# A change to a kernel

A Trainium2 kernel in raw Bass. Each change is traced through the code before it is run; then its result is given, and at the end why.

## The inputs

From the reference program:

~~~python
kernel_name = 'mk_gps_d1_gnn_r8_a2d5f0'
~~~

The reference program's inputs, by name, type and shape:

~~~text
x: float32 [1250, 512]
src: int32 [20000]
dst: int32 [20000]
L0_gnn_W1: float32 [512, 512]
L0_gnn_b1: float32 [512]
L0_gnn_W2: float32 [512, 512]
L0_gnn_b2: float32 [512]
L0_mix_Wq: float32 [512, 512]
L0_mix_Wk: float32 [512, 512]
L0_mix_Wv: float32 [512, 512]
L0_mix_W1: float32 [512, 512]
L0_mix_W2: float32 [512, 512]
L0_ffn_gate_weight: float32 [1, 512, 8]
L0_ffn_experts: float32 [8, 512, 512]
~~~

## The kernel

This version passes the check below. Parts that the changes do not touch are left out, as marked.

~~~python
from contextlib import ExitStack
import numpy as np
import concourse.bass as bass
from concourse import mybir
ALU = mybir.AluOpType
ACT = mybir.ActivationFunctionType
F32 = mybir.dt.float32
F32R = mybir.dt.float32r
BF16 = mybir.dt.bfloat16
F16 = mybir.dt.float16
I32 = mybir.dt.int32
U32 = mybir.dt.uint32
I8 = mybir.dt.int8
AX = mybir.AxisListType.X
N, D, E = 1250, 512, 20000
NE, TOPK = 8, 1250 // 8
TT = 125
NT = N // TT
C = D // 128
ET = 125
NE_T = E // ET
UN = 3
DB = 98
NB = -(-N // DB)
NPAD = NB * DB
SPANS = [(0, 4), (4, 8), (8, NB)]
EXACT = 4096.0
LN_EPS, CLIP_EPS, SINKHORN = 1e-5, 1e-6, 8
SLOT = TOPK // 2
NS = NE * 2
SHIFTS = [27, 23, 19, 15, 11, 7, 3, 0]
KB = 1024
BEHIND = ([[("context", 2 * b), ("context", 2 * b + 1)] for b in range(5)]
# ... lines 34 to 37 left out
    def use(name, banks, *read_by):
        k = turn.get(banks, 0)
        turn[banks] = k + 1
        b = banks[k % len(banks)]
        uses[name] = (b, filled[b] + 1, readers[b])
        filled[b] += 1
        readers[b] = list(read_by)
# ... lines 45 to 103 left out
def gps_block(nc, x_in, src_t, dst_t, dst_in, gW1T, gb1, gW2T, gb2, WqT, WkT, Wv, mW1, mW2T,
              gate_w, experts, out):
    plan = psum_plan()
    scratch = nc.dram_tensor("scratch", [N, 2 * D], F32).ap()
    with ExitStack() as ctx:
        base = nc.sbuf_base + (-nc.sbuf_base) % 32
        def at(name, shape, dt, off):
            return nc.alloc_sbuf_tensor_at(name, shape, dt, offset=base + int(off))
        areas = {"a": [int(162.5 * KB), 168 * KB], "b": [204 * KB, int(207.8 * KB)],
                 "c": [148 * KB, 160 * KB]}
        def small(name, shape, dt, area):
            size = int(np.prod(shape[1:])) * mybir.dt.size(dt)
            off = areas[area][0]
            areas[area][0] += size + (-size) % 32
            assert areas[area][0] <= areas[area][1], (name, areas[area])
            return at(name, shape, dt, off)
        def sem(name):
            return ctx.enter_context(nc.semaphore(name))
        X = at("X", [128, NT, D], F32, 0)
        XNH = at("XNH", [128, NT, D], F32R, 20 * KB)
        XNL = at("XNL", [128, NT, D], F32R, 40 * KB)
        H1H = at("H1H", [128, NT, D], F32R, 20 * KB)
        H1L = at("H1L", [128, NT, D], F32R, 40 * KB)
        XTH = at("XTH", [128, C, N], F32R, 60 * KB)
        XTL = at("XTL", [128, C, N], F32R, 80 * KB)
        EH = at("EH", [128, 4, D], F32R, 60 * KB)
        EL = at("EL", [128, 4, D], F32R, 68 * KB)
        TH = at("TH", [128, C, D], F32R, 60 * KB)
        TL = at("TL", [128, C, D], F32R, 68 * KB)
        QTH = at("QTH", [128, 2, C, TT + 3], F32R, 60 * KB)
        QTL = at("QTL", [128, 2, C, TT + 3], F32R, 64 * KB)
        VPH = at("VPH", [128, C, D], F32R, 76 * KB)
        VPL = at("VPL", [128, C, D], F32R, 84 * KB)
        HOT_S = at("HOT_S", [128, UN, N], BF16, 92 * KB)
        HOT_D = at("HOT_D", [128, UN, DB], BF16, 99.375 * KB)
        ZH = at("ZH", [128, C, N], F32R, 60 * KB)
        ZL = at("ZL", [128, C, N], F32R, 80 * KB)
        WKH = at("WKH", [128, C, D], F32R, 100 * KB)
        WKL = at("WKL", [128, C, D], F32R, 108 * KB)
        W1H = at("W1H", [128, C, D], F32R, 100 * KB)
        W1L = at("W1L", [128, C, D], F32R, 108 * KB)
        WVH = at("WVH", [128, C, D], F32R, 100 * KB)
        WVL = at("WVL", [128, C, D], F32R, 108 * KB)
        WQH = at("WQH", [128, C, D], F32R, 116 * KB)
        WQL = at("WQL", [128, C, D], F32R, 124 * KB)
        MPH = at("MPH", [128, C, D], F32R, 116 * KB)
        MPL = at("MPL", [128, C, D], F32R, 124 * KB)
        XF = at("XF", [128, NT, D], F32, 132 * KB)
        K = at("K", [128, NT, D], F32, 132 * KB)
        RAW_C = at("RAW_C", [128, C, D], F32, 152 * KB)
        AT = at("AT", [128, NB, NT, DB], F32R, 100 * KB)
        AL = at("AL", [128, NB, NT, DB], I8, 150 * KB)
        RAW_A = at("RAW_A", [128, C, D], F32, 168 * KB)
        RAW_B = at("RAW_B", [128, C, D], F32, 176 * KB)
        KMAX = at("KMAX", [128, D], F32, 186 * KB)
        Q = at("Q", [128, NT, D], F32, 168 * KB)
        W2H = at("W2H", [128, C, D], F32R, 188 * KB)
        W2L = at("W2L", [128, C, D], F32R, 196 * KB)
        CPH = at("CPH", [128, C, D], F32R, 188 * KB)
        CPL = at("CPL", [128, C, D], F32R, 196 * KB)
        DROW = at("DROW", [128, 2, ET], I32, 40 * KB)
        EDGE = at("EDGE", [128, 2, NE_T], I32, 41 * KB)
# ... lines 166 to 173 left out
        AC = at("AC", [128, 2, 5, DB], F32R, 184 * KB)
# ... lines 175 to 179 left out
        Y = at("Y", [128, NT, D], F32, 100 * KB)
        YT = at("YT", [128, 2, C, TT + 3], F32, 144 * KB)
        YX = at("YX", [128, 12, 2, D], F32, 60 * KB)
        FTH = at("FTH", [128, 2, C, SLOT + 2], F32R, 112 * KB)
        FTL = at("FTL", [128, 2, C, SLOT + 2], F32R, 115 * KB)
        FO = at("FO", [128, 4, D], F32, 52 * KB)
        WEH = [at(f"WEH{s}", [128, C, D], F32R, o * KB) for s, o in enumerate((20, 36, 120))]
        WEL = [at(f"WEL{s}", [128, C, D], F32R, (o + 8) * KB) for s, o in enumerate((20, 36, 120))]
        RAW_E = at("RAW_E", [128, C, D], F32, 136 * KB)
        GREP = at("GREP", [128, NT, 128], F32, 168 * KB)
        GT = at("GT", [128, N], F32, 173 * KB)
        RANK = at("RANK", [128, N], F32, 178 * KB)
        M_GT = at("M_GT", [128, N], BF16, 183 * KB)
        M_EQ = at("M_EQ", [128, N], BF16, 185.5 * KB)
        M_TIE = at("M_TIE", [128, N], BF16, 188 * KB)
        M_SEL = at("M_SEL", [128, N], BF16, 190.5 * KB)
        ROUTE = at("ROUTE", [128, NT, NS * SLOT], BF16, 168 * KB)
        ident = small("ident", [128, 128], F32, "a")
        ones = small("ones", [128, 128], F32, "a")
        tri = small("tri", [128, 128], F32, "a")
        iota = small("iota", [128, NPAD], F16, "a")
        srcf = small("srcf", [128, NE_T + UN], F32, "a")
        ndst = small("ndst", [128, NE_T + UN], F32, "a")
        diag = small("diag", [128, C, 128], F32, "b")
        ESUM = at("ESUM", [128, D], F32, 204 * KB)
        bias = at("bias", [128, D], F32, 204 * KB)
        stat = small("stat", [128, NT, 6], F32, "b")
        mv = small("mv", [128, NT, 2], F32, "b")
        rstd = small("rstd", [128, 4, NT], F32, "b")
        rmax = small("rmax", [128, NT], F32, "b")
        rsum = small("rsum", [128, 2, NT], F32, "b")
        kmt = small("kmt", [128, C], F32, "b")
        krs = small("krs", [128, 2, C], F32, "b")
        degs = small("degs", [128, NT], F32, "b")
        onesr = small("onesr", [128, 2], F32R, "b")
        odeg = small("odeg", [128, 2, NB], F32, "b")
        many = small("many", [128, 2], F32, "b")
        flag = small("flag", [128, 1], I32, "b")
        tab = small("tab", [128, 2, NB + 2], I32, "b")
        zero = small("zero", [128, TT + 3], BF16, "b")
        gw = small("gw", [128, C, NE], F32, "c")
# ... lines 221 to 238 left out
        tokv = small("tokv", [128, 3, NS], F32, "c")
        idx = small("idx", [128, 2, NS], I32, "c")
        PS = [ctx.enter_context(nc.psum_tensor(f"ps{b}", [128, 512], F32)) for b in range(8)]
        def view(name, chunks=C):
            return PS[plan[name][0]].rearrange("p (c t) -> p c t", c=chunks)
        full = [sem(f"bank_full{b}") for b in range(8)]
        ld_x = [sem(f"ld_x{n}") for n in range(5)]
        loads = {n: sem(f"ld_{n}") for n in ("edges", "w1", "w2", "wk", "wq", "wv", "b1", "b2", "g1",
                                             "g2", "gate", "exp")}
        done = {n: sem(n) for n in (
            "consts rconsts w_hi w_lo el_split dve_chain pool_chain var_ready sqrt_ready xf_ready xnh_ready "
            "xnl_ready xth_ready xtl_ready grp_ready blen_ready tab_ready mph_ready mpl_ready "
            "far_step k_stored kmax_step diag_ready rmax_ready q_exp q_ready k_shift k_exp eh_ready el_ready "
            "esum_ready krs_ready e_used xm_added vph_ready vpl_ready th_ready tl_ready cph_ready "
            "cpl_ready zero_ready adj_full adj_hi adj_lo qth_ready qtl_ready qp_added flag_in "
            "flag_ready zh_ready zl_ready ac_ready ac_used degrow_ready deg_ready t_ready h1h_ready "
            "h1l_ready x_final y_ready var2_ready sqrt2_ready yt_ready yt_used p_ready grep_ready "
            "gt_ready ind_ready prefix_ready msel_ready rowtot_ready route_ready idx_ready st_scratch "
            "st_out fth_ready ftl_ready fo_ready").split()}
        gathered = [sem(f"gathered{j}") for j in range(NS)]
        scattered = [sem(f"scattered{s}") for s in range(4)]
        hot_src = [sem(f"hot_src{s}") for s in range(UN)]
        hot_dst = [sem(f"hot_dst{s}") for s in range(UN)]
        hot_used = [sem(f"hot_used{s}") for s in range(UN)]
        splits = [(RAW_A, WKH, WKL, "wk"), (RAW_B, WQH, WQL, "wq"), (RAW_C, W2H, W2L, "w2"),
                  (RAW_C, W1H, W1L, "w1"), (RAW_C, WVH, WVL, "wv"), (RAW_G1, G1H, G1L, "g1"),
                  (RAW_G2, G2H, G2L, "g2")]
        NW = len(splits)
        order = {s[3]: n + 1 for n, s in enumerate(splits)}
        def reads(eng, name):
            eng.wait_ge(full[plan[name][0]], plan[name][1])
        block = ctx.enter_context(nc.Block())
        @block.sync
        def _(sp):
            def rows(w):
                return w.rearrange("(c p) f -> p c f", p=128)
            def tiles(a, i, n=1):
                return a[TT * i:TT * (i + n), :].rearrange("(i p) f -> p i f", p=TT)
            for n in range(5):
                sp.dma_start(X[0:TT, 2 * n:2 * n + 2, :], tiles(x_in, 2 * n, 2)).then_inc(ld_x[n], 16)
            sp.dma_start(DROW[0:NE_T // 2], dst_in).then_inc(loads["edges"], 16)
            sp.dma_start(EDGE[0:ET, 0, :], src_t).then_inc(loads["edges"], 16)
            sp.dma_start(EDGE[0:ET, 1, :], dst_t).then_inc(loads["edges"], 16)
            sp.dma_start(RAW_A[:], rows(WkT)).then_inc(loads["wk"], 16)
            sp.dma_start(RAW_B[:], rows(WqT)).then_inc(loads["wq"], 16)
# ... lines 284 to 289 left out
            sp.dma_start(RAW_G1[:], rows(gW1T)).then_inc(loads["g1"], 16)
            sp.dma_start(bias[0:TT, :], gb1.rearrange("(a f) -> a f", a=1).broadcast_to([TT, D])).then_inc(loads["b1"], 16)
            reads(sp, f"h{NT - 1}")
            sp.dma_start(RAW_G2[:], rows(gW2T)).then_inc(loads["g2"], 16)
            sp.wait_ge(done["t_ready"], NT)
            sp.dma_start(bias[0:TT, :], gb2.rearrange("(a f) -> a f", a=1).broadcast_to([TT, D])).then_inc(loads["b2"], 16)
            reads(sp, f"z2_2_{C - 1}")
            sp.dma_start(gw[:], rows(gate_w[0])).then_inc(loads["gate"], 16)
# ... lines 298 to 319 left out
        def _(pool):
            count = [0]
            def link(ins):
                count[0] += 1
                ins.then_inc(done["pool_chain"], 1)
                pool.wait_ge(done["pool_chain"], count[0])
            link(nc.gpsimd.memset(ones[:], 1.0))
            link(nc.gpsimd.affine_select(out=ident[:], in_=ones[:], pattern=[[-1, 128]], compare_op=ALU.is_equal,
                                         fill=0.0, base=0, channel_multiplier=1))
            link(nc.gpsimd.affine_select(out=tri[:], in_=ones[:], pattern=[[1, 128]], compare_op=ALU.is_gt,
                                         fill=0.0, base=0, channel_multiplier=-1))
            for n, (step, base) in enumerate(((1, 1), (-1, NE_T))):
                link(nc.gpsimd.iota(gio[:, n, :].rearrange("p (h g) -> p h g", h=2), [[step, 2], [2 * step, NE_T // 2]],
                                    base=base, channel_multiplier=0, allow_small_or_imprecise_dtypes=True))
            link(nc.gpsimd.iota(gio[:, 2, :], [[UN, NE_T]], base=0, channel_multiplier=0,
                                allow_small_or_imprecise_dtypes=True))
            link(nc.gpsimd.iota(blk[:, 0:1], [[0, 1]], base=0, channel_multiplier=DB,
                                allow_small_or_imprecise_dtypes=True))
            link(nc.gpsimd.iota(blk[:, 1:2], [[0, 1]], base=DB - 1, channel_multiplier=DB,
                                allow_small_or_imprecise_dtypes=True))
            nc.gpsimd.iota(iota[:], [[1, NPAD]], base=0, channel_multiplier=0,
                           allow_small_or_imprecise_dtypes=True).then_inc(done["consts"], 1)
            def split_lo(n, raw, hi, lo):
                pool.wait_ge(done["w_hi"], n)
                nc.gpsimd.tensor_tensor(lo[:], raw[:], hi[:].bitcast(F32), ALU.subtract).then_inc(done["w_lo"], 1)
            for i in range(NT):
                if i == 0:
                    split_lo(order["wk"], *splits[0][:3])
                    pool.wait_ge(done["tab_ready"], 1)
                if i == 3:
                    split_lo(order["wq"], *splits[1][:3])
                if i == 6:
                    split_lo(order["w2"], *splits[2][:3])
                pool.wait_ge(done["xnh_ready"], i + 1)
                nc.gpsimd.tensor_tensor(XNL[0:TT, i, :], XF[0:TT, i, :], XNH[0:TT, i, :].bitcast(F32),
                                        ALU.subtract).then_inc(done["xnl_ready"], 1)
            for n in (order["w1"], order["wv"]):
                split_lo(n, *splits[n - 1][:3])
            for i in range(NT):
                pool.wait_ge(done["k_exp"], i + 1)
                if i == 0:
                    link(nc.gpsimd.tensor_copy(ESUM[0:TT, :], K[0:TT, 0, :]))
                elif i < NT - 1:
                    link(nc.gpsimd.tensor_tensor(ESUM[0:TT, :], ESUM[0:TT, :], K[0:TT, i, :], ALU.add))
                else:
                    nc.gpsimd.tensor_tensor(ESUM[0:TT, :], ESUM[0:TT, :], K[0:TT, i, :],
                                            ALU.add).then_inc(done["esum_ready"], 1)
            split_lo(6, *splits[5][:3])
            split_lo(7, *splits[6][:3])
            reads(pool, f"z2_2_{C - 1}")
            link(nc.gpsimd.affine_select(out=blkones[:].rearrange("p (e c) -> p e c", c=16),
                                         in_=ones[:].rearrange("p (e c) -> p e c", c=16),
                                         pattern=[[-16, NE], [0, 16]], compare_op=ALU.is_ge, fill=0.0,
                                         base=0, channel_multiplier=1))
            link(nc.gpsimd.affine_select(out=blkones[:].rearrange("p (e c) -> p e c", c=16),
                                         in_=blkones[:].rearrange("p (e c) -> p e c", c=16),
                                         pattern=[[16, NE], [0, 16]], compare_op=ALU.is_ge, fill=0.0,
                                         base=15, channel_multiplier=-1))
            link(nc.gpsimd.affine_select(out=pick[:], in_=ones[:, 0:NE], pattern=[[-16, NE]],
                                         compare_op=ALU.is_equal, fill=0.0, base=0, channel_multiplier=1))
            link(nc.gpsimd.iota(cb[:, 0:1], [[0, 1]], base=0, channel_multiplier=1))
            link(nc.gpsimd.iota(e1[:], [[0, NT], [1, NE]], base=1, channel_multiplier=0,
                                allow_small_or_imprecise_dtypes=True))
            link(nc.gpsimd.iota(e156[:], [[TOPK, NE]], base=0, channel_multiplier=0,
                                allow_small_or_imprecise_dtypes=True))
            link(nc.gpsimd.memset(reset[:], 1.0))
            link(nc.gpsimd.memset(reset[:, :, 0:1], 0.0))
            nc.gpsimd.iota(tid[:, 0, :], [[TT, NT]], base=1, channel_multiplier=1).then_inc(done["rconsts"], 1)
            for e in range(3):
                split_lo(NW + e + 1, RAW_E, WEH[e], WEL[e])
            pool.wait_ge(done["st_scratch"], 2 * 16 * NT)
            pool.wait_ge(done["idx_ready"], 1)
            def gather(j):
                nc.gpsimd.indirect_dma_start(
                    out=YX[0:SLOT, j % 12].rearrange("p a f -> p (a f)"), out_offset=None, in_=scratch,
                    in_offset=bass.IndirectOffsetOnAxis(ap=idx[0:SLOT, 0, j:j + 1].bitcast(U32), axis=0)).then_inc(gathered[j], 16)
            for j in range(12):
                gather(j)
            pool.wait_ge(done["st_out"], 16 * NT)
            for j in range(NS):
                pool.wait_ge(done["fo_ready"], j + 1)
                nc.gpsimd.indirect_dma_start(
                    out=out, in_=FO[0:SLOT, j % 4, :], in_offset=None,
                    out_offset=bass.IndirectOffsetOnAxis(ap=idx[0:SLOT, 1, j:j + 1].bitcast(U32), axis=0),
                    bounds_check=N - 1, oob_is_err=False).then_inc(scattered[j % 4], 16)
# ... lines 405 to 407 left out
        def _(pe):
            def opens(name):
                for what, value in plan[name][2]:
                    pe.wait_ge(done[what], value)
                return PS[plan[name][0]]
            def closes(name, ins):
                ins.then_inc(full[plan[name][0]], 1)
            def product(name, ps, stationary, moving, chunks, between=None):
                pairs = [(a, b, c) for c in range(chunks) for a, b in ((0, 0), (0, 1), (1, 0))]
                for n, (a, b, c) in enumerate(pairs):
                    if n == 1 and between is not None:
                        between()
                    mm = pe.matmul(ps, stationary[a](c), moving[b](c), start=(n == 0), stop=(n == len(pairs) - 1))
                closes(name, mm)
            def block_of(t, f, w=128, off=0):
                return lambda c: t[:, c, f * w + off:(f + 1) * w + off]
            def rows_of(t):
                return lambda c: t[:, c, :]
# ... lines 426 to 442 left out
            def tile_product(name, i, wh, wl):
                product(name, opens(name)[0:TT, :], (block_of(XTH, i, TT), block_of(XTL, i, TT)), (rows_of(wh), rows_of(wl)), C)
# ... lines 445 to 449 left out
            for i in range(NT):
                if i == 4:
                    pe.wait_ge(done["kmax_step"], NT)
                    opens("kmt")
                    for c in range(C):
                        mm = pe.transpose(view("kmt")[:, c, 0:TT], KMAX[0:TT, 128 * c:128 * (c + 1)], ident[0:TT, 0:TT])
                    closes("kmt", mm)
                if i == 7:
                    pe.wait_ge(done["diag_ready"], 1)
                    closes("kmb", pe.matmul(opens("kmb")[0:TT, :], ones[:, 0:TT], diag[:].rearrange("p c f -> p (c f)"),
                                            start=True, stop=True))
# ... lines 461 to 472 left out
            def context(i):
                pe.wait_ge(done["el_ready"], i + 1)
                for c in range(C):
                    ps = opens(f"tt{c}") if i == 0 else PS[plan[f"tt{c}"][0]]
                    f = slice(128 * c, 128 * (c + 1))
                    pe.matmul(ps[:], XNH[0:TT, i, f], EH[0:TT, i % 4, :], start=(i == 0), stop=False)
                    pe.matmul(ps[:], XNH[0:TT, i, f], EL[0:TT, i % 4, :], start=False, stop=False)
                    mm = pe.matmul(ps[:], XNL[0:TT, i, f], EH[0:TT, i % 4, :], start=False, stop=(i == NT - 1))
                    if i == NT - 1:
                        closes(f"tt{c}", mm)
                    elif c == C - 1:
                        mm.then_inc(done["e_used"], 1)
            def values(_):
                pe.wait_ge(done["esum_ready"], 1)
                ps = opens("ks")
                for c in range(C):
                    mm = pe.matmul(ps[:, c:c + 1], ESUM[0:TT, 128 * c:128 * (c + 1)], ones[0:TT, 0:1], start=True, stop=True)
                closes("ks", mm)
                pe.wait_ge(done["tl_ready"], C)
                pe.wait_ge(done["vpl_ready"], C)
                for c in range(C):
                    product(f"cp{c}", opens(f"cp{c}")[:], (block_of(TH, c), block_of(TL, c)), (rows_of(VPH), rows_of(VPL)), C)
                turn_q(0)
            def turn_q(i):
                pe.wait_ge(done["q_ready"], i + 1)
                opens(f"qt{i}")
                for c in range(C):
                    mm = pe.transpose(view(f"qt{i}")[:, c, 0:TT], Q[0:TT, i, 128 * c:128 * (c + 1)], ident[0:TT, 0:TT])
                closes(f"qt{i}", mm)
            def attend(i):
                if i + 1 < NT:
                    turn_q(i + 1)
                pe.wait_ge(done["qtl_ready"], i + 1)
                if i == 0:
                    pe.wait_ge(done["cpl_ready"], C)
                product(f"qp{i}", opens(f"qp{i}")[0:TT, :],
                        (lambda c: QTH[:, i % 2, c, 0:TT], lambda c: QTL[:, i % 2, c, 0:TT]), (rows_of(CPH), rows_of(CPL)), C)
            for b in range(4, 8):
                opens(f"adj{b}")
            pe.wait_ge(done["tab_ready"], 1)
            pe.wait_ge(done["zero_ready"], 1)
            for s in range(UN):
                pe.sem_inc(hot_used[s], 1)
            for b in range(NB):
                if b >= 2:
                    pe.wait_ge(done["adj_hi"], b - 1)
                    pe.wait_ge(done["adj_lo"], b - 1)
                half = [PS[4 + 2 * (b % 2) + h] for h in range(2)]
                def add_zero(h, **flags):
                    return pe.matmul(half[h][0:TT, 0:5 * DB], zero[0:1, 0:TT], iota[0:1, 0:5 * DB], skip_group_check=True, **flags)
                for h in range(2):
                    add_zero(h, start=True, stop=False)
                first = pe.value_load(tab[0:1, 0, b:b + 1], min_val=0, max_val=NB * NE_T)
                end = pe.value_load(tab[0:1, 0, b + 1:b + 2], min_val=1, max_val=NB * NE_T)
                with pe.Fori(first, end) as n:
                    for s in range(UN):
                        pe.wait_ge(hot_dst[s], n + 1)
                        pe.wait_ge(hot_src[s], n + 1)
                        for k in range(NT):
                            mm = pe.matmul(half[k // 5][0:TT, (k % 5) * DB:(k % 5 + 1) * DB], HOT_S[0:ET, s, TT * k:TT * (k + 1)],
                                           HOT_D[0:ET, s, :], start=False, stop=False, skip_group_check=True)
                        mm.then_inc(hot_used[s], 1)
                for h in range(2):
                    mm = add_zero(h, start=False, stop=True)
                mm.then_inc(done["adj_full"], 1)
                for what, i in BEHIND[b]:
                    {"context": context, "values": values, "attend": attend}[what](i)
            pe.wait_ge(done["flag_in"], 1)
            closes("flag", pe.matmul(opens("flag")[0:1, 0:1], many[0:TT, 1:2], ones[0:TT, 0:1], start=True, stop=True))
            pe.wait_ge(done["flag_ready"], 1)
            large = pe.value_load(flag[0:1, 0:1], min_val=0, max_val=1)
            def aggregate(layer, hi, lo):
                for ch, (b0, b1) in enumerate(SPANS):
                    w = (b1 - b0) * DB
                    names = [f"z{layer}_{ch}_{f}" for f in range(C)] + ([f"deg{ch}"] if layer == 1 else [])
                    def operands(k, f):
                        if f == C:
                            return [onesr[0:TT, :]]
                        return [t[0:TT, k, 128 * f:128 * (f + 1)] for t in (hi, lo)]
                    def place(f):
                        return PS[plan[names[f]][0]][0:(2 if f == C else 128), 0:w]
                    for f, name in enumerate(names):
                        opens(name)
                        for n, a in enumerate(operands(0, f)):
                            pe.matmul(place(f), a, AT[0:TT, b0:b1, 0, :], start=(n == 0), stop=False)
                    with pe.If(large > 0):
                        for k in range(NT):
                            pe.wait_ge(done["ac_ready"], ((layer - 1) * 3 + ch) * NT + k + 1)
# ... lines 561 to 563 left out
                            mm.then_inc(done["ac_used"], 1)
                    with pe.Else():
                        pe.nop()
                    for f, name in enumerate(names):
# ... lines 568 to 572 left out
            def dense(name, i, wh, wl):
                product(name, opens(name)[0:TT, :], (block_of(ZH, i, TT), block_of(ZL, i, TT)), (rows_of(wh), rows_of(wl)), C)
# ... lines 575 to 589 left out
            def turn_y(i):
                pe.wait_ge(done["y_ready"], i + 1)
                opens(f"yt{i}")
                for c in range(C):
                    mm = pe.transpose(view(f"yt{i}")[:, c, 0:TT], Y[0:TT, i, 128 * c:128 * (c + 1)], ident[0:TT, 0:TT])
                closes(f"yt{i}", mm)
            def logits(i):
                pe.wait_ge(done["yt_ready"], i + 1)
                for c in range(C):
                    mm = pe.matmul(PS[plan["logits"][0]][0:TT, NE * i:NE * (i + 1)], YT[:, i % 2, c, 0:TT], gw[:, c, :],
                                   start=(c == 0), stop=(c == C - 1))
                if i == NT - 1:
                    closes("logits", mm)
                else:
                    mm.then_inc(done["yt_used"], 1)
# ... lines 605 to 659 left out
        def _(act):
            def copy(o, i, **kw):
                return nc.scalar.activation(o, i, ACT.Copy, **kw)
            def split_hi(n, raw, hi, load, value=16):
                act.wait_ge(loads[load], value)
                copy(hi[:], raw[:]).then_inc(done["w_hi"], 1)
            def split_named(name):
                n = order[name] - 1
                split_hi(n, splits[n][0], splits[n][1], name)
# ... lines 669 to 679 left out
            for i in range(NT):
# ... lines 681 to 683 left out
                ps = PS[plan[f"k{i}"][0]]
                copy(K[0:TT, i, :], ps[0:TT, :]).then_inc(done["k_stored"], 1)
            split_named("w1")
            for i in range(NT):
                ps = PS[plan[f"q{i}"][0]]
                act.wait_ge(done["rmax_ready"], i + 1)
                if i == 0:
                    act.wait_ge(done["w_lo"], order["wq"])
                nc.scalar.activation(Q[0:TT, i, :], ps[0:TT, :], ACT.Exp, bias=rmax[0:TT, i:i + 1],
                                     accum_out=rsum[0:TT, 0, i:i + 1]).then_inc(done["q_exp"], 1)
            for c in range(C):
                reads(act, f"mp{c}")
                copy(MPH[:, c, :], PS[plan[f"mp{c}"][0]][:]).then_inc(done["mph_ready"], 1)
            split_named("wv")
            for i in range(NT):
                act.wait_ge(done["k_shift"], i + 1)
                nc.scalar.activation(K[0:TT, i, :], K[0:TT, i, :], ACT.Exp).then_inc(done["k_exp"], 1)
            for c in range(C):
                reads(act, f"vp{c}")
                copy(VPH[:, c, :], PS[plan[f"vp{c}"][0]][:]).then_inc(done["vph_ready"], 1)
            def round_exp(i):
                if i < NT:
                    act.wait_ge(done["k_exp"], i + 1)
                    if i >= 4:
                        act.wait_ge(done["e_used"], i - 3)
                    copy(EH[0:TT, i % 4, :], K[0:TT, i, :]).then_inc(done["eh_ready"], 1)
            def block_counts(b):
                act.wait_ge(done["adj_full"], b + 1)
                for h in range(2):
                    src = PS[4 + 2 * (b % 2) + h][0:TT, 0:5 * DB]
                    ins = nc.scalar.activation(AT[0:TT, b, 5 * h:5 * h + 5, :].rearrange("p k d -> p (k d)"), src, ACT.Copy,
                                               accum_out=odeg[0:TT, h, b:b + 1])
                ins.then_inc(done["adj_hi"], 1)
            def round_q(i):
                reads(act, f"qt{i}")
                if i >= 2:
                    reads(act, f"qp{i - 2}")
                copy(QTH[:, i % 2, :, 0:TT], view(f"qt{i}")[:, :, 0:TT]).then_inc(done["qth_ready"], 1)
            for i in range(4):
                round_exp(i)
            act.wait_ge(done["tab_ready"], 1)
            for b in range(NB):
                first = act.value_load(tab[0:1, 0, b:b + 1], min_val=0, max_val=NB * NE_T)
                end = act.value_load(tab[0:1, 0, b + 1:b + 2], min_val=1, max_val=NB * NE_T)
                behind = act.value_load(tab[0:1, 1, b:b + 1], min_val=-UN * NB * NE_T, max_val=NE_T)
                with act.Fori(first, end) as n:
                    for s in range(UN):
                        col = nc.s_assert_within(UN * n + behind + s, 0, NE_T + UN - 1,
                                                 skip_runtime_bounds_check_because="lo + UN (n - first) < hi + UN")
                        act.wait_ge(hot_used[s], n + 1)
                        nc.scalar.activation(HOT_D[0:ET, s, :], iota[0:ET, DB * b:DB * (b + 1)], ACT.Abs,
                                             bias=ndst[0:ET, bass.ds(col, 1)]).then_inc(done["far_step"], 1)
                        act.wait_ge(done["far_step"], UN * n + s + 1)
                        nc.scalar.activation(HOT_D[0:ET, s, :], HOT_D[0:ET, s, :], ACT.Relu, scale=-1.0,
                                             bias=ones[0:ET, 0:1]).then_inc(hot_dst[s], 1)
                if b >= 1:
                    block_counts(b - 1)
                if b < 5:
                    round_exp(2 * b + 4)
                    round_exp(2 * b + 5)
                if b == 5:
                    for c in range(C):
                        reads(act, f"tt{c}")
                        copy(TH[:, c, :], PS[plan[f"tt{c}"][0]][:]).then_inc(done["th_ready"], 1)
                if b == 6:
                    act.wait_ge(done["krs_ready"], 1)
                    for c in range(C):
                        reads(act, f"cp{c}")
                        copy(CPH[:, c, :], PS[plan[f"cp{c}"][0]][:], scale=krs[:, 1, c:c + 1]).then_inc(done["cph_ready"], 1)
                    round_q(0)
                for what, i in BEHIND[b]:
                    if what == "attend" and i + 1 < NT:
                        round_q(i + 1)
            block_counts(NB - 1)
            reads(act, f"qp{NT - 1}")
            split_named("g1")
            def z_hi(layer):
                for ch, (b0, b1) in enumerate(SPANS):
                    c0, w = b0 * DB, min(b1 * DB, N) - b0 * DB
                    for f in range(C):
                        name = f"z{layer}_{ch}_{f}"
                        reads(act, name)
                        if layer == 2 and ch == f == 0:
                            reads(act, f"h{NT - 1}")
                        copy(ZH[:, f, c0:c0 + w], PS[plan[name][0]][:, 0:w]).then_inc(done["zh_ready"], 1)
            z_hi(1)
            for i in range(NT):
                act.wait_ge(done["t_ready"], i + 1)
                nc.scalar.activation(H1H[0:TT, i, :], PS[plan[f"h{i}"][0]][0:TT, :], ACT.Relu).then_inc(done["h1h_ready"], 1)
            act.wait_ge(done["w_lo"], order["g1"])
            split_named("g2")
            z_hi(2)
            def split_expert(e):
                if e >= 3:
                    reads(act, f"fo{2 * (e - 3) + 1}")
                split_hi(NW + e, RAW_E, WEH[e % 3], "exp", 16 * (e + 1))
            def copy_yt(i):
                reads(act, f"yt{i}")
                if i >= 2:
                    act.wait_ge(done["yt_used"], i - 1)
                copy(YT[:, i % 2, :, 0:TT], view(f"yt{i}")[:, :, 0:TT]).then_inc(done["yt_ready"], 1)
# ... lines 785 to 808 left out
        def _(dve):
            V = nc.vector
            count = [0]
            def link(ins):
                count[0] += 1
                ins.then_inc(done["dve_chain"], 1)
                dve.wait_ge(done["dve_chain"], count[0])
            def after(name, value):
                dve.wait_ge(done[name], value)
            def ps_of(name):
                return PS[plan[name][0]]
            t = slice(0, TT)
            def variance(w, signal):
                V.tensor_scalar(rstd[t, 0, w], mv[t, w, 1], LN_EPS, None, ALU.add).then_inc(done[signal], 1)
            def inverse_root(w):
                link(V.reciprocal(rstd[t, 2, w], rstd[t, 1, w]))
                link(V.tensor_tensor(rstd[t, 3, w], rstd[t, 2, w], rstd[t, 2, w], ALU.mult))
                link(V.tensor_tensor(rstd[t, 3, w], rstd[t, 3, w], rstd[t, 0, w], ALU.mult))
                link(V.tensor_scalar(rstd[t, 3, w], rstd[t, 3, w], -0.5, 1.5, ALU.mult, ALU.add))
                link(V.tensor_tensor(rstd[t, 2, w], rstd[t, 2, w], rstd[t, 3, w], ALU.mult))
# ... lines 829 to 842 left out
            G = NE_T // 2
            dve.wait_ge(loads["edges"], 48)
            V.tensor_reduce(grp[0:G, 0, :], DROW[0:G], AX, ALU.min)
            link(V.tensor_reduce(grp[0:G, 1, :], DROW[0:G], AX, ALU.max))
            after("consts", 1)
            V.tensor_copy(onesr[:], ones[:, 0:2])
            V.memset(zero[:], 0.0).then_inc(done["zero_ready"], 1)
            for n in range(2):
                for h in range(2):
                    ins = V.tensor_scalar(dg2[0:G, n, G * h:G * (h + 1)], ident[0:G, 0:G], grp[0:G, n, h:h + 1], None, ALU.mult)
            ins.then_inc(done["grp_ready"], 1)
            V.memset(srcf[0:ET, NE_T:NE_T + UN], -1.0)
            V.memset(ndst[0:ET, NE_T:NE_T + UN], 1.0)
            V.tensor_copy(srcf[0:ET, 0:NE_T], EDGE[0:ET, 0, :])
            V.tensor_scalar(ndst[0:ET, 0:NE_T], EDGE[0:ET, 1, :], -1.0, None, ALU.mult)
            reads(dve, "bounds")
            ps = ps_of("bounds")
            b_ = slice(0, NB)
            link(V.tensor_scalar(bw[b_, 0, :], ps[b_, 0:NE_T], blk[b_, 1:2], None, ALU.is_le))
            link(V.scalar_tensor_tensor(bw[b_, 1, :], ps[b_, NE_T:2 * NE_T], blk[b_, 0:1], bw[b_, 0, :], ALU.is_ge, ALU.mult))
            V.tensor_tensor(bw[b_, 2, :], bw[b_, 1, :], gio[b_, 0, :], ALU.mult)
            link(V.tensor_tensor(bw[b_, 3, :], bw[b_, 1, :], gio[b_, 1, :], ALU.mult))
            V.tensor_reduce(blh[b_, 2:3], bw[b_, 2, :], AX, ALU.max)
            link(V.tensor_reduce(blh[b_, 3:4], bw[b_, 3, :], AX, ALU.max))
            link(V.tensor_scalar(blh[b_, 4:5], blh[b_, 3:4], -1.0, float(NE_T), ALU.mult, ALU.add))
            link(V.tensor_scalar(blh[b_, 1:2], blh[b_, 4:5], float(NE_T - 1), None, ALU.min))
            link(V.scalar_tensor_tensor(blh[b_, 5:6], blh[b_, 1:2], 1.0, blh[b_, 2:3], ALU.add, ALU.max))
            link(V.tensor_tensor(blh[b_, 6:7], blh[b_, 5:6], blh[b_, 1:2], ALU.subtract))
            V.tensor_scalar(bw[b_, 0, :], gio[b_, 2, :], blh[b_, 6:7], None, ALU.is_lt, ALU.add,
                            accum_out=blh[b_, 0:1]).then_inc(done["blen_ready"], 1)
            for i in range(NT):
# ... lines 874 to 877 left out
            ps = ps_of("bases")
            link(V.tensor_copy(tab[0:1, 0, 0:NB + 1], ps[0:1, 0:NB + 1]))
            V.scalar_tensor_tensor(tab[0:1, 1, 0:NB], tab[0:1, 0, 0:NB], -float(UN), ps[0:1, 32:32 + NB], ALU.mult,
                                   ALU.add).then_inc(done["tab_ready"], 1)
            after("tab_ready", 1)
            for i in range(NT):
                after("k_stored", i + 1)
                ps = ps_of(f"k{i}")[0:TT, :]
                if i == 0:
                    V.tensor_copy(KMAX[0:TT, :], ps).then_inc(done["kmax_step"], 1)
                else:
                    after("kmax_step", i)
                    V.tensor_tensor(KMAX[0:TT, :], ps, KMAX[0:TT, :], ALU.max).then_inc(done["kmax_step"], 1)
            def q_scale(i):
                after("q_exp", i + 1)
                link(V.reciprocal(rsum[0:TT, 1, i:i + 1], rsum[0:TT, 0, i:i + 1]))
                V.tensor_scalar(Q[0:TT, i, :], Q[0:TT, i, :], rsum[0:TT, 1, i:i + 1], None, ALU.mult).then_inc(done["q_ready"], 1)
            def shift(i):
                if i == 0:
                    reads(dve, "kmb")
                after("k_stored", i + 1)
                V.tensor_tensor(K[0:TT, i, :], K[0:TT, i, :], ps_of("kmb")[0:TT, :], ALU.subtract).then_inc(done["k_shift"], 1)
            for i in range(NT):
                reads(dve, f"q{i}")
                V.tensor_reduce(rmax[0:TT, i:i + 1], ps_of(f"q{i}")[0:TT, :], AX, ALU.max, negate=True).then_inc(done["rmax_ready"], 1)
                if i == 3:
                    reads(dve, "kmt")
                    link(V.tensor_reduce(kmt[:], view("kmt")[:, :, 0:TT], AX, ALU.max))
                    for c in range(C):
                        ins = V.tensor_scalar(diag[:, c, :], ident[:], kmt[:, c:c + 1], None, ALU.mult)
                    ins.then_inc(done["diag_ready"], 1)
                if i >= 1:
                    q_scale(i - 1)
# ... lines 911 to 925 left out
            def exp_left(i):
                if i < NT:
                    after("eh_ready", i + 1)
                    V.tensor_tensor(EL[0:TT, i % 4, :], K[0:TT, i, :], EH[0:TT, i % 4, :].bitcast(F32), ALU.subtract).then_inc(done["el_ready"], 1)
            for i in range(4):
                exp_left(i)
            def counts_left(b):
                after("adj_hi", b + 1)
                for h in range(2):
                    src = PS[4 + 2 * (b % 2) + h][0:TT, 0:5 * DB].rearrange("p (k d) -> p k d", k=5)
                    ins = V.tensor_tensor(AL[0:TT, NB - 1 - b, 5 * h:5 * h + 5, :], src,
                                          AT[0:TT, b, 5 * h:5 * h + 5, :].bitcast(F32), ALU.subtract)
                ins.then_inc(done["adj_lo"], 1)
            def add_attention(i):
                reads(dve, f"qp{i}")
                V.tensor_tensor(X[0:TT, i, :], ps_of(f"qp{i}")[0:TT, :], X[0:TT, i, :], ALU.add).then_inc(done["qp_added"], 1)
            def q_left(i):
                after("qth_ready", i + 1)
                V.tensor_tensor(QTL[:, i % 2, :, 0:TT], view(f"qt{i}")[:, :, 0:TT], QTH[:, i % 2, :, 0:TT].bitcast(F32),
                                ALU.subtract).then_inc(done["qtl_ready"], 1)
            after("xm_added", NT)
            for b in range(NB):
                first = dve.value_load(tab[0:1, 0, b:b + 1], min_val=0, max_val=NB * NE_T)
                end = dve.value_load(tab[0:1, 0, b + 1:b + 2], min_val=1, max_val=NB * NE_T)
                behind = dve.value_load(tab[0:1, 1, b:b + 1], min_val=-UN * NB * NE_T, max_val=NE_T)
                with dve.Fori(first, end) as n:
                    for s in range(UN):
                        col = nc.s_assert_within(UN * n + behind + s, 0, NE_T + UN - 1,
                                                 skip_runtime_bounds_check_because="lo + UN (n - first) < hi + UN")
                        dve.wait_ge(hot_used[s], n + 1)
                        V.tensor_scalar(HOT_S[0:ET, s, :], iota[0:ET, 0:N], srcf[0:ET, bass.ds(col, 1)], None,
                                        ALU.is_equal).then_inc(hot_src[s], 1)
                if b >= 1:
                    counts_left(b - 1)
                if b < 5:
                    exp_left(2 * b + 4)
                    exp_left(2 * b + 5)
                if b == 5:
                    for c in range(C):
                        after("th_ready", c + 1)
                        V.tensor_tensor(TL[:, c, :], ps_of(f"tt{c}")[:], TH[:, c, :].bitcast(F32), ALU.subtract).then_inc(done["tl_ready"], 1)
                if b == 6:
                    reads(dve, "ks")
                    link(V.reciprocal(krs[:, 0, :], ps_of("ks")[:, 0:C]))
                    V.tensor_scalar(krs[:, 1, :], krs[:, 0, :], float(D) ** -0.5, None, ALU.mult).then_inc(done["krs_ready"], 1)
                    for c in range(C):
                        after("cph_ready", c + 1)
# ... lines 973 to 975 left out
                for what, i in BEHIND[b]:
                    if what == "attend":
                        if i + 1 < NT:
                            q_left(i + 1)
                        if i >= 1:
                            add_attention(i - 1)
            counts_left(NB - 1)
            add_attention(NT - 1)
            link(V.tensor_reduce(many[0:TT, 0:1], odeg[0:TT], mybir.AxisListType.XY, ALU.add))
            V.tensor_scalar(many[0:TT, 1:2], many[0:TT, 0:1], EXACT, None, ALU.is_gt).then_inc(done["flag_in"], 1)
            reads(dve, "flag")
            V.tensor_scalar(flag[0:1, 0:1], ps_of("flag")[0:1, 0:1], 0.5, None, ALU.is_gt).then_inc(done["flag_ready"], 1)
            after("flag_ready", 1)
            large = dve.value_load(flag[0:1, 0:1], min_val=0, max_val=1)
            def aggregate(layer):
                for ch, (b0, b1) in enumerate(SPANS):
# ... lines 992 to 1015 left out
            for i in range(NT + 1):
                if i < NT:
                    reads(dve, f"h{i}")
                    ps = ps_of(f"h{i}")[0:TT, :]
                    V.scalar_tensor_tensor(ps, bias[0:TT, :], degs[0:TT, i:i + 1], ps, ALU.mult, ALU.add).then_inc(done["t_ready"], 1)
                if i:
                    after("h1h_ready", i)
# ... lines 1023 to 1026 left out
            def layernorm_of(p):
                after("sqrt2_ready", p + 1)
                inverse_root(slice(2 * p, 2 * p + 2))
                for i in (2 * p, 2 * p + 1):
                    V.tensor_scalar(Y[0:TT, i, :], X[0:TT, i, :], mv[0:TT, i, 0:1], rstd[0:TT, 2, i:i + 1],
                                    ALU.subtract, ALU.mult).then_inc(done["y_ready"], 1)
# ... lines 1033 to 1062 left out
            for r, s in enumerate(SHIFTS):
                link(V.tensor_tensor(pre[:, 1:2], pre[:, 0:1], ctab[:, r:r + 1], ALU.bitwise_or))
                link(V.tensor_scalar(M_GT[:], GT[:], pre[:, 1:2].bitcast(F32), None, ALU.is_ge, ALU.add, accum_out=cnt[:, 0:1]))
                V.tensor_scalar(cnt[:, 1:2], cnt[:, 0:1], float(TOPK), None, ALU.is_ge).then_inc(done["ind_ready"], 1)
                reads(dve, f"rad{r}")
                twice = 1 if s else 2
# ... lines 1069 to 1106 left out
            for i in range(NT):
                V.tensor_scalar(ROUTE[t, i, :], iota[t, 0:NS * SLOT], slot[t, i:i + 1], None, ALU.is_equal).then_inc(done["route_ready"], 1)
            reads(dve, "slots")
            u = slice(0, SLOT)
# ... lines 1111 to 1134 left out
_OUT = ((N, D), "float32")
def kernel(**inputs):
# ... lines 1137 to 1140 left out
    def tr(name):
        return _np.ascontiguousarray(_np.asarray(inputs[name]).T)
    def edges(name):
        return _np.ascontiguousarray(_np.asarray(inputs[name]).reshape(NE_T, ET).T)
# ... lines 1145 to 1155 left out
    for name, a in host.items():
        a = _np.ascontiguousarray(a)
        arrays[f"in_{name}"] = a
        args.append(nc.dram_tensor(f"in_{name}", a.shape, _mybir.dt.from_np(a.dtype), kind="ExternalInput").ap())
    out = nc.dram_tensor("out_x", _OUT[0], _mybir.dt.float32, kind="ExternalOutput").ap()
# ... lines 1161 to 1164 left out
~~~

## The check

Each version is built for the chip and then run in the instruction-level simulator with its race detector on. The run must end, and the outputs must be finite and agree with the reference within bounds. A version can fail by a data race, a semaphore race, a deadlock, NaN or inf, wrong values, a read of memory that it has not written, or a refusal by the build. The simulator fills memory that was never written with NaN and refuses most reads of bytes that still belong to an earlier tile.

## Change 1, to the kernel above

~~~diff
--- before.py
+++ after.py
@@ -199,7 +199,7 @@
         tri = small("tri", [128, 128], F32, "a")
         iota = small("iota", [128, NPAD], F16, "a")
         srcf = small("srcf", [128, NE_T + UN], F32, "a")
-        ndst = small("ndst", [128, NE_T + UN], F32, "a")
+        dstf = small("dstf", [128, NE_T + UN], F32, "a")
         diag = small("diag", [128, C, 128], F32, "b")
         ESUM = at("ESUM", [128, D], F32, 204 * KB)
         bias = at("bias", [128, D], F32, 204 * KB)
@@ -248,7 +248,7 @@
         done = {n: sem(n) for n in (
             "consts rconsts w_hi w_lo el_split dve_chain pool_chain var_ready sqrt_ready xf_ready xnh_ready "
             "xnl_ready xth_ready xtl_ready grp_ready blen_ready tab_ready mph_ready mpl_ready "
-            "far_step k_stored kmax_step diag_ready rmax_ready q_exp q_ready k_shift k_exp eh_ready el_ready "
+            "k_stored kmax_step diag_ready rmax_ready q_exp q_ready k_shift k_exp eh_ready el_ready "
             "esum_ready krs_ready e_used xm_added vph_ready vpl_ready th_ready tl_ready cph_ready "
             "cpl_ready zero_ready adj_full adj_hi adj_lo qth_ready qtl_ready qp_added flag_in "
             "flag_ready zh_ready zl_ready ac_ready ac_used degrow_ready deg_ready t_ready h1h_ready "
@@ -355,7 +355,7 @@
                                         ALU.subtract).then_inc(done["xnl_ready"], 1)
             for n in (order["w1"], order["wv"]):
                 split_lo(n, *splits[n - 1][:3])
-            for i in range(NT):
+            def add_exp(i):
                 pool.wait_ge(done["k_exp"], i + 1)
                 if i == 0:
                     link(nc.gpsimd.tensor_copy(ESUM[0:TT, :], K[0:TT, 0, :]))
@@ -364,6 +364,20 @@
                 else:
                     nc.gpsimd.tensor_tensor(ESUM[0:TT, :], ESUM[0:TT, :], K[0:TT, i, :],
                                             ALU.add).then_inc(done["esum_ready"], 1)
+            for b in range(NB):
+                first = pool.value_load(tab[0:1, 0, b:b + 1], min_val=0, max_val=NB * NE_T)
+                end = pool.value_load(tab[0:1, 0, b + 1:b + 2], min_val=1, max_val=NB * NE_T)
+                behind = pool.value_load(tab[0:1, 1, b:b + 1], min_val=-UN * NB * NE_T, max_val=NE_T)
+                with pool.Fori(first, end) as n:
+                    for s in range(UN):
+                        col = nc.s_assert_within(UN * n + behind + s, 0, NE_T + UN - 1,
+                                                 skip_runtime_bounds_check_because="lo + UN (n - first) < hi + UN")
+                        pool.wait_ge(hot_used[s], n + 1)
+                        nc.gpsimd.tensor_scalar(HOT_D[0:ET, s, :], iota[0:ET, DB * b:DB * (b + 1)], dstf[0:ET, bass.ds(col, 1)],
+                                                None, ALU.is_equal).then_inc(hot_dst[s], 1)
+                if b < 5:
+                    add_exp(2 * b)
+                    add_exp(2 * b + 1)
             split_lo(6, *splits[5][:3])
             split_lo(7, *splits[6][:3])
             reads(pool, f"z2_2_{C - 1}")
@@ -721,21 +735,7 @@
                 copy(QTH[:, i % 2, :, 0:TT], view(f"qt{i}")[:, :, 0:TT]).then_inc(done["qth_ready"], 1)
             for i in range(4):
                 round_exp(i)
-            act.wait_ge(done["tab_ready"], 1)
             for b in range(NB):
-                first = act.value_load(tab[0:1, 0, b:b + 1], min_val=0, max_val=NB * NE_T)
-                end = act.value_load(tab[0:1, 0, b + 1:b + 2], min_val=1, max_val=NB * NE_T)
-                behind = act.value_load(tab[0:1, 1, b:b + 1], min_val=-UN * NB * NE_T, max_val=NE_T)
-                with act.Fori(first, end) as n:
-                    for s in range(UN):
-                        col = nc.s_assert_within(UN * n + behind + s, 0, NE_T + UN - 1,
-                                                 skip_runtime_bounds_check_because="lo + UN (n - first) < hi + UN")
-                        act.wait_ge(hot_used[s], n + 1)
-                        nc.scalar.activation(HOT_D[0:ET, s, :], iota[0:ET, DB * b:DB * (b + 1)], ACT.Abs,
-                                             bias=ndst[0:ET, bass.ds(col, 1)]).then_inc(done["far_step"], 1)
-                        act.wait_ge(done["far_step"], UN * n + s + 1)
-                        nc.scalar.activation(HOT_D[0:ET, s, :], HOT_D[0:ET, s, :], ACT.Relu, scale=-1.0,
-                                             bias=ones[0:ET, 0:1]).then_inc(hot_dst[s], 1)
                 if b >= 1:
                     block_counts(b - 1)
                 if b < 5:
@@ -852,9 +852,9 @@
                     ins = V.tensor_scalar(dg2[0:G, n, G * h:G * (h + 1)], ident[0:G, 0:G], grp[0:G, n, h:h + 1], None, ALU.mult)
             ins.then_inc(done["grp_ready"], 1)
             V.memset(srcf[0:ET, NE_T:NE_T + UN], -1.0)
-            V.memset(ndst[0:ET, NE_T:NE_T + UN], 1.0)
+            V.memset(dstf[0:ET, NE_T:NE_T + UN], -1.0)
             V.tensor_copy(srcf[0:ET, 0:NE_T], EDGE[0:ET, 0, :])
-            V.tensor_scalar(ndst[0:ET, 0:NE_T], EDGE[0:ET, 1, :], -1.0, None, ALU.mult)
+            V.tensor_copy(dstf[0:ET, 0:NE_T], EDGE[0:ET, 1, :])
             reads(dve, "bounds")
             ps = ps_of("bounds")
             b_ = slice(0, NB)
~~~

### Trace

1. The diff, hunk by hunk.
 - `small` list: `ndst` becomes `dstf`, with the same shape `[128, NE_T + UN]`, F32, area "a".
 - Semaphores: `far_step` is dropped from `done`.
 - Pool: the ESUM loop becomes `add_exp(i)`. A 13-trip loop over b reads `tab` into registers, waits `hot_used[s]`, writes `HOT_D[:, s, :]` from `iota` and `dstf`, and increments `hot_dst[s]`. For b < 5 it then runs two `add_exp` calls.
 - ACT: the `tab_ready` wait, the three register loads and the Abs/Relu loop go.
 - DVE: the pad of `dstf` is -1.0 and the body is a plain copy of `EDGE[:, 1, :]`.

2. Names and space. `dstf` takes the bytes that `ndst` took (163 words, 652 bytes, padded to 672), so area "a" does not move. The printed uses of `ndst` and `far_step` all lie in removed lines. Closed for the printed text.

3. Is the formula the same? Before: Relu(1 - |iota - dst|), which is 1 on equality and 0 at any other integer. Now it is `is_equal` of `iota` with `dstf`. `iota` is F16 and runs to NPAD - 1 = 13·98 - 1 = 1273, below 2048, so it is exact. The pad was +1.0, giving |iota + 1| ≥ 1 and Relu 0. It is now -1.0, and no iota equals it, so again 0. Output 0/1 in BF16 is exact. Values agree.

4. Is the operand set legal on Pool? `HOT_D`, `iota` and `dstf` are all SBUF, starting at partition 0 with 125 partitions. No PSUM operand appears, which the Trainium skill's PSUM page would forbid on this engine. The scalar is a `[125, 1]` F32 column, `bass.ds(col, 1)`, with col at most NE_T + UN - 1 = 162 and width 163. DVE builds `HOT_S` in the same form with `srcf`. Pool's kept code uses elementwise ops with comparison opcodes only in `affine_select`; the printed lines show nothing that refuses `tensor_scalar`. In bounds.

5. Who writes the inputs before the first Pool read?
 - `dstf`: DVE writes memset and copy, then passes several `link` waits before it issues the op that increments `tab_ready`. DVE is strict FIFO. Pool waits `done["tab_ready"], 1` in its i == 0 trip, long before the loop.
 - `tab`: plane 0 closes with `link`, plane 1 carries the `tab_ready` increment. Covered.
 - `iota`: Pool's own write, ending in `consts`, without a `link`. The skill warns that consecutive Pool instructions are no barrier. Here DVE does `after("consts", 1)` before work that leads to `tab_ready`, and Pool waits that. Covered by a semaphore path.

6. Loop counts. With first = tab[b], end = tab[b+1], let block 0 run n = 0..3 and block 1 begin at n = 4. At n = 0 Pool waits `hot_used[s]` ≥ 1, which PE gives by `pe.sem_inc(hot_used[s], 1)`. The increment to `hot_dst[s]` makes it 1, meeting PE's `n + 1`. PE's last matmul for s raises `hot_used[s]` to 2, releasing n = 1. At n = 4 Pool needs 5, which block 0's fourth trip supplied. In the last block `end` is the total for all three engines. `hot_dst[s]` has one incrementing engine, Pool, in place of ACT, so one wait has one source. No semaphore ambiguity.

7. Does Pool's new order make a cycle? Block 0 of PE needs HOT_S from DVE and HOT_D from Pool. Pool reaches it after `split_lo` for w1 and wv, each needing ACT's `w_hi`, which ACT issues before any `round_exp`. `add_exp(0)` needs `k_exp` 1; ACT issues all ten k_exp before its b loop. Middle: ACT at b = 0 does `round_exp(4)`, waiting `e_used` ≥ 1 from context(0), behind block 0 of PE, which no longer needs ACT for HOT_D. That context needs `el_ready`, from DVE's four early `exp_left`. Last: `add_exp(9)` sits after Pool's block 4 and raises `esum_ready`. `values` waits for it, and its wrapper has BEHIND entries 0 to 4 as contexts, so values comes no earlier than after block 5. Pool's block 4 does not wait on it. `split_lo(6)` now follows block 12, while ACT splits g1 only after `block_counts(NB - 1)`. No cycle.

8. Delayed ESUM reads of K: can AT or AL overwrite K first? K is 132 to 152 KB. AT block b begins at 100 KB + 3920b bytes; b = 8 is the first to touch 132 KB (133760 to 137680 against 135168). Its writer waits `adj_full` 9, which PE raises after `values`, if that sits before block 8; `values` waits `esum_ready`. `values`, from which ACT's b = 6 branch takes cp0 to cp3, confirms it: ACT reads `cp{c}` in b = 6, PE makes cp only after waiting `esum_ready`, and AT[8] is written at ACT's b = 9. AL reaches K only in slots 0 to 2, b ≥ 10. Ordered.

9. HOT_D against older bytes. HOT_D starts at 99.375 KB = 101760 and ends at 102348. XTL starts at 81920 and holds 20000 bytes, ending at 101920. So 160 bytes are shared: chunk 3, columns 1210 to 1249, tile 9. Does Pool wait for the last PE reader of XTL? Removed ACT writes followed ACT's reads of `vp{c}`. Pool's wait for w_hi of wv comes after ACT's Q activations, so all q products are done. `MPH`/`MPL` and `xm_added` point to a later tile product with XTL. For it the path is `hot_used[s]` ≥ 1: PE gives that after `opens("adj4")` to `opens("adj7")`, which wait for the readers of earlier results in banks 4 to 7. Which results those are is fixed in psum_plan, partly left out. PE matmuls complete in program order, so a wait on a reader of any result at or after the last such product covers it. The printed lines show no gap but do not fully show the closure.

10. ACT without `tab_ready`: what did it protect? Only register loads from `tab`. `block_counts` waits `adj_full`, `round_exp` waits `k_exp` and `e_used`, TH copies wait `tt{c}`, `round_q` waits `qt`/`qp`. Each remaining write has its own wait; QTH over TH follows the reads of all four cp banks. Sound.

11. Pool neighbours. HOT_D writes stand beside ESUM links on disjoint bytes. `pool_chain` counts only static `link` calls, none inside `Fori`, so the count stays right. Sharing ports with DVE costs time only.

12. Weighing. No fault is established. The riskiest access is Pool's first HOT_D write over the tail of XTL, held by `pool.wait_ge(hot_used[s], n + 1)` with PE's `opens` before its `sem_inc`; the residual doubt is a data race there, and less so a refusal of the Pool operand form. The forecast is a pass.

Verdict before the run: it passes the check (chance of passing: 80 in 100).

### Result

The version read memory that it had not written, or went out of bounds.

~~~text
RuntimeError: Attempt to read data for sbuf tensor EH_56 (id: 13) accessed memory that's potentially conflicting with
  - TH_58 (line 111, 
~~~

## Trying a fix

The message says that a read of `EH` (id 13) meets bytes that now belong to `TH`; line 111 is part of the `TH` entry. Both start at 60 KB, so `EH` slot 1 and `TH` chunk 1 share 62 to 64 KB. In `context(9)` PE closes `tt1` after c = 1 but still reads slot 9 % 4 = 1 for c = 2 and 3, while `reads(act, "tt1")` already releases the copy into `TH[:, 1, :]`. Before, a later trip of ACT's block 5 loop had to wait for `hot_used` from PE's block 5, behind `context(9)`. Removing that `Fori` removed this order, which step 10 overlooked; `adj_full` 5 comes before the context. The repair must order the copies after the whole context: `tt3` closes on its last matmul. `TL` over `EL` follows through `th_ready`; `round_q(0)` already waits for all four `cp` results.

~~~diff
--- before.py
+++ after.py
@@ -743,4 +743,5 @@
                     round_exp(2 * b + 5)
                 if b == 5:
+                    reads(act, f"tt{C - 1}")
                     for c in range(C):
                         reads(act, f"tt{c}")
~~~

The closing matmul of `tt3` is the last reader of `EH` and `EL` in `context(9)`, and PE matmuls complete in order, so no `TH` or `TL` write can now precede such a read. The wait adds no cycle, since `context(9)` needs only `el_ready` 10, which DVE supplies at b = 4. What remains is another order that the removed ACT loop gave silently, or the first `HOT_D` write over the tail of `XTL`. A pass is likely. Chance of passing: 83 in 100.

The patched version passed the check.

The pass confirms the cause and the order through `tt3`; the patched version was not run on a chip. The patch cures the fault. It also makes the copy into `TH` chunk 0 wait for the rest of `context(9)`, an order which that chunk did not need. Two slips: `exp_left(9)` runs at b == 2, not "at b = 4", and the closing matmul reads only `EH`; `EL` is read by the one before.

## Why change 1 failed

The deciding rule comes from the code's own placement: a write to overlaid bytes must be ordered after their last reader. The full bank of `tt1` does not give that order, because PE still reads the slot for `tt2` and `tt3`; the full bank of `tt3` does. The old cover needed a second trip in block 5; the trip counts are not printed. The Trainium skill's TensorE page says matmuls complete in program order. A chip could be harmed too (not run): the skill's overview calls unsynchronised access to the same memory a real hazard.

The trace in hindsight. Step 10 went wrong. It asked what `tab_ready` protected, answered "Only register loads", and said "Each remaining write has its own wait", listing "TH copies wait `tt{c}`" as enough. The wait `hot_used[s]` inside the removed loop was never weighed as a wait that held ACT back. Of the overlays on these bytes, step 10 checked only that of `QTH` on `TH`.

Step 7 noted that PE's block 0 "no longer needs ACT for HOT_D", but tested the loosened order only for cycles. Step 9 spent its doubt on `HOT_D` over `XTL`, and step 12 wrongly called that the riskiest access; the patched version passed with that pair unchanged. The sums in steps 8 and 9 are correct.

To carry over. When a loop is moved off an engine, list its semaphore waits, and for each later write into overlaid bytes, by that engine or by one that waits for it, find the wait that follows the last reader of the old tensor, not only the wait on the write's source.
